# A change to a kernel

A Trainium2 kernel in raw Bass. Each change is traced through the code before it is run; then its result is given, and at the end why.

## The inputs

The reference program's inputs, by name, type and shape:

~~~text
L0_attn_query: float32 [1, 4096, 256]
L0_attn_Wq: float32 [256, 256]
L0_attn_bq: float32 [256]
L0_attn_Wk: float32 [256, 256]
L0_attn_bk: float32 [256]
L0_attn_Wv: float32 [256, 256]
L0_attn_bv: float32 [256]
L0_attn_Wo: float32 [256, 256]
L0_attn_bo: float32 [256]
L0_attn_gq: float32 [256]
L0_attn_betaq: float32 [256]
L0_attn_gk: float32 [256]
L0_attn_betak: float32 [256]
L0_attn_gv: float32 [256]
L0_attn_betav: float32 [256]
L0_attn_go: float32 [256]
L0_attn_betao: float32 [256]
L0_attn_scale: float32 []
L0_ffn_scale: float32 [256]
L0_ffn_centroids: float32 [8, 256]
L0_ffn_up_w: float32 [8, 256, 1024]
L0_ffn_down_w: float32 [8, 512, 256]
~~~

## The kernel

This version passes the check below. Parts that the changes do not touch are left out, as marked.

~~~python
from contextlib import ExitStack
import concourse.bass as bass
from concourse import mybir
ALU = mybir.AluOpType
ACT = mybir.ActivationFunctionType
AX = mybir.AxisListType
F32 = mybir.dt.float32
F32R = mybir.dt.float32r
BF16 = mybir.dt.bfloat16
I32 = mybir.dt.int32
U16 = mybir.dt.uint16
P = 128
N = 4096
D = 256
DC = D // P
NT = N // P
E = 8
HID = 512
HC = HID // P
ST = NT + E - 1
PAD = 16
CH = 4
CT = CH * P
NCH = NT // CH
YW = 3 * D + E
ROWA = 2 * D + 1
LN_EPS = 1e-5
RMS_EPS = 1e-6
G_, B_, BETA_, FS_, SCALE_ = 0, 8, 16, 24, 26
NV = 27
C_NEAR, C_TRI, C_PICK, C_SCAN, C_HEAD, C_SUM, C_END = 0, 384, 640, 896, 1024, 1152, 1280
def build(nc, x, wq, wk, wv, wo, vectors, centroids, up_w, down_w, consts, blocks, eye, out):
    with ExitStack() as ctx:
        sem = lambda name: ctx.enter_context(nc.semaphore(name))
        block_arena = [(nc.sbuf_base + 63) // 64 * 64]
        def place(name, shape, dt, at=None):
            size = 4 if dt in (F32, F32R, I32) else 2
            for n in shape[1:]:
                size *= n
            size = (size + 31) // 32 * 32
            if at is None:
                at = block_arena[0]
                block_arena[0] += size
            return nc.alloc_sbuf_tensor_at(name, shape, dt, offset=at), at
        up_sb, at_up = place("up_sb", [P, E, DC, 2 * HID], F32)
        down_sb, at_down = place("down_sb", [P, E, HC, D], F32)
        xs, _ = place("xs", [P, NT, D], F32, at=at_up)
        q_sp, _ = place("q_sp", [P, NT, D], BF16, at=at_up + 4 * NT * D)
        k_sp, _ = place("k_sp", [P, NT, D], BF16, at=at_up + 6 * NT * D)
        w_raw, _ = place("w_raw", [P, 4, DC, D], F32, at=at_down)
        diag, _ = place("diag", [P, 8, P], F32, at=at_down + 8192)
        w_cen, _ = place("w_cen", [P, DC, YW + D], F32, at=at_down + 12288)
        diag16, _ = place("diag16", [P, 3, 8, P], BF16, at=at_down + 20736)
        sgn_row, _ = place("sgn_row", [P, 4, D], F32, at=at_down + 26880)
        v_sp, at_v = place("v_sp", [P, PAD + NT + PAD, D], BF16)
        q_t, at_q = place("q_t", [P, DC, N], BF16)
        blk_tab, _ = place("blk_tab", [P, N], BF16)
# ... lines 58 to 62 left out
        wo_hi, _ = place("wo_hi", [P, DC, D], F32R)
        wo_lo, _ = place("wo_lo", [P, DC, D], F32R)
        thr, _ = place("thr", [P, 4 * D], F32)
        fs_row, _ = place("fs_row", [P, D], F32)
        b_row, _ = place("b_row", [P, 4 * D], BF16)
        b_pick, _ = place("b_pick", [P, P], BF16)
        xn, at_xn = zip(*[place(f"xn{k}", [P, D + 2], F32) for k in range(4)])
        x_hi, at_xh = zip(*[place(f"x_hi{k}", [P, DC, P], F32R) for k in range(2)])
        x_lo, at_xl = zip(*[place(f"x_lo{k}", [P, DC, P], F32R) for k in range(2)])
        junk = [place(f"junk{k}", [P, D], BF16)[0] for k in range(4)]
        sq, at_sq = zip(*[place(f"sq{k}", [P, D], F32) for k in range(2)])
        cst, _ = place("cst", [P, C_END], BF16)
        ident, _ = place("ident", [P, P], F32)
        ident16, _ = place("ident16", [P, P], BF16)
        ones16, _ = place("ones16", [P, P], BF16)
        mean_w, _ = place("mean_w", [P, P], F32)
        ones32, _ = place("ones32", [P, P], F32)
        zeros16, _ = place("zeros16", [P, CT], BF16, at=at_q)
        vec_raw, _ = place("vec_raw", [NV, P], F32, at=at_q + 1024)
        vc, _ = place("vc", [P, NV], F32)
        cen_raw, _ = place("cen_raw", [E, D], F32, at=at_q + 2048)
        small, _ = place("small", [P, 128], F32)
        b16, _ = place("b16", [P, 24], BF16)
        eps4, _ = place("eps4", [P, 4, 4], F32)
        half_neg, _ = place("half_neg", [P, 4], F32)
        st6, _ = place("st6", [P, 2, 6], F32)
        mv2, _ = place("mv2", [P, 2, 2], F32)
        mv, _ = place("mv", [P, NT, 2], F32)
        pw, _ = place("pw", [P, 6, 4], F32)
        pv, _ = place("pv", [P, 4], F32)
        rstd, _ = place("rstd", [P, NT], F32)
        nmr, _ = place("nmr", [P, NT], F32)
        rms, _ = place("rms", [P, NT], F32)
        ss, _ = place("ss", [P, NT, 4], F32)
        rs, _ = place("rs", [P, NT, 4], F32)
        nx, _ = place("nx", [P, NT], F32)
        ny, _ = place("ny", [P, E], F32)
        dots, _ = place("dots", [P, NT, E], F32)
        ra, _ = place("ra", [P, NT, E], F32, at=at_xh[0])
        rb, _ = place("rb", [P, NT, E], F32, at=at_xh[1])
        hot, _ = place("hot", [P, NT, E], F32, at=at_xl[0])
        hot16, _ = place("hot16", [P, NT, E], BF16)
        eidx, _ = place("eidx", [P, E], F32)
        lev, _ = place("lev", [P, NT], F32)
        rt, _ = place("rt", [P, 4, NT], F32)
        r8, _ = place("r8", [P, 6, E], F32)
        pos, _ = place("pos", [P, NT], I32)
        ids, _ = place("ids", [P, NT], I32)
        tile_no, _ = place("tile_no", [P, ST], F32)
        tcmp, _ = place("tcmp", [1, ST, E], F32)
        tex, _ = place("tex", [1, ST], F32)
        expert, _ = place("expert", [1, ST], I32)
        none, _ = place("none", [ST, P], I32)
        slot_id, _ = place("slot_id", [P, ST], I32)
# ... lines 117 to 120 left out
        sc16, _ = place("sc16", [P, D], BF16)
        sv_row, _ = place("sv_row", [P, D], F32, at=at_sq[0])
        m_f, _ = place("m_f", [P, D], F32, at=at_xl[1])
        m_hi, _ = place("m_hi", [P, D], BF16, at=at_sq[1])
        m_lo, _ = place("m_lo", [P, D], BF16, at=at_sq[1] + 2 * D)
        neg16, _ = place("neg16", [P, 2], BF16)
        thr2, _ = place("thr2", [P, 2], F32)
# ... lines 128 to 137 left out
        bank = [ctx.enter_context(nc.psum_tensor(f"bank{k}", [P, 512], F32)) for k in range(8)]
        rows_a = nc.dram_tensor("rows_a", (N, ROWA), F32, kind="Internal").ap()
        rows_s = nc.dram_tensor("rows_s", (N, D), BF16, kind="Internal").ap()
        slots = nc.dram_tensor("slots", (ST * P, 1), I32, kind="Internal").ap()
# ... lines 142 to 151 left out
        diag_made, rows_made, w_centred, w_high = sem("diag_made"), sem("rows_made"), sem("w_centred"), sem("w_high")
        setup_done, none_made, tables_made = sem("setup_done"), sem("none_made"), sem("tables_made")
        dve_n, pool_n = sem("dve_n"), sem("pool_n")
        group_n, aggr_done, norm_n, sq_done, out_n, fs_made, neg_made, rows_clear = sem("group_n"), sem("aggr_done"), sem("norm_n"), sem("sq_done"), sem("out_n"), sem("fs_made"), sem("neg_made"), sem("rows_clear")
        stats_done, rstd_done, xn_done, rms_put = sem("stats_done"), sem("rstd_done"), sem("xn_done"), sem("rms_put")
        xt_done, hi_done, lo_done = sem("xt_done"), sem("hi_done"), sem("lo_done")
        row_put = [sem(f"row_put{k}") for k in range(4)]
        qk_done, v_done, squared, qk_rs, v_rs = (sem("qk_done"), sem("v_done"), sem("squared"),
                                                     sem("qk_rs"), sem("v_rs"))
        spiked, dots_done, nx_done, st_n = sem("spiked"), sem("dots_done"), sem("nx_done"), sem("st_n")
        sums_done, qt_done, qt_kept = sem("sums_done"), sem("qt_done"), sem("qt_kept")
        hot_done, ranks_done, pos_done, none_put, id_put, ids_back = (
            sem("hot_done"), sem("ranks_done"), sem("pos_done"), sem("none_put"), sem("id_put"), sem("ids_back"))
        m_done, cvec_done, sv_done = sem("m_done"), sem("cvec_done"), sem("sv_done")
        at_done, at_spiked, wo_done, wo_sq, wo_rs, s_made = (sem("at_done"), sem("at_spiked"), sem("wo_done"),
                                                            sem("wo_sq"), sem("wo_rs"), sem("s_made"))
# ... lines 168 to 174 left out
        def after(eng, s, count):
            if not isinstance(count, int) or count > 0:
                eng.wait_ge(s, count)
        def tile_of(buffer, t):
            return buffer[:, bass.ds(t, 1), :].rearrange("p a n -> p (a n)")
        def chain(eng, s):
            count = [0]
            def step(ins):
                count[0] += 1
                ins.then_inc(s, 1)
                eng.wait_ge(s, count[0])
            return step
# ... lines 187 to 214 left out
        def _(pe):
# ... lines 216 to 231 left out
            for mark, where in ((1, 6), (2, 4)):
                pe.wait_ge(diag_made, mark)
                for h in range(2):
                    last = pe.matmul(bank[where + h][:, :], ones32[:, :], diag[:, 4 * h:4 * h + 4, :],
                                     start=True, stop=True)
                last.then_inc(rows_made, 1)
            pe.wait_ge(diag_made, 3)
            pe.matmul(bank[7][:, 0:D], ones32[:, :], diag[:, 0:2, :], start=True, stop=True)
            for c in range(DC):
                last = pe.matmul(bank[7][:, D:D + E], ones32[:, :], small[:, 64 + E * c:64 + E * c + E],
                                 start=(c == 0), stop=(c == DC - 1))
            last.then_inc(rows_made, 1)
            pe.wait_ge(diag_made, 4)
            for h in range(2):
                for part in range(3):
                    last = pe.matmul(bank[4 + h][32 * part:32 * part + 32, :], ones16[:, 0:32],
# ... lines 248 to 250 left out
            def transpose_x(k, i):
                t, s = k + 4 * i, k % 2
                pe.wait_ge(xn_done, t + 1)
                for c in range(DC):
                    last = pe.transpose(bank[s][:, c * P:(c + 1) * P], xn[k % 4][:, c * P:(c + 1) * P], ident[:, :])
                last.then_inc(xt_done, 1)
            def project(k, i):
                t, s = k + 4 * i, k % 2
                pe.wait_ge(lo_done, t + 1)
                after(pe, spiked, 3 * (t - 1))
                after(pe, dots_done, t - 1)
                for b, c0, c1, done in ((2 + s, 0, 2 * D, qk_done), (4 + s, 2 * D, YW, v_done)):
                    first = True
                    for left, right in ((x_hi, w_hi), (x_hi, w_lo), (x_lo, w_hi)):
                        for c in range(DC):
# ... lines 266 to 285 left out
            def step_a(k, i):
                if k < NT:
                    transpose_x(k, i)
                if 0 <= k - 1 < NT:
                    project(k - 1, i)
                if 0 <= k - 3 < NT:
                    accumulate(k - 3, i)
# ... lines 293 to 361 left out
            def turn_rows(k, i):
                s = k + 4 * i
                pe.wait_ge(got[k % 4], 32 * (k // 4 + i + 1))
                after(pe, ext_kept, s)
                for c in range(DC):
                    last = pe.transpose(bank[4][:, c * P:(c + 1) * P], row_a[k % 4][:, c * P:(c + 1) * P], ident[:, :])
                last.then_inc(ext_done, 1)
            def turn_hidden(k, i):
                s = k + 4 * i
                pe.wait_ge(act_done, s + 1)
                after(pe, eht_kept, s)
                for c in range(HC):
                    last = pe.transpose(bank[5][:, c * P:(c + 1) * P], e_act[k % 2][:, c * P:(c + 1) * P], ident[:, :])
                last.then_inc(eht_done, 1)
            def expert_up(k, i):
                s = k + 4 * i
                e = pe.value_load(expert[0:1, bass.ds(s, 1)], min_val=0, max_val=E - 1)
                pe.wait_ge(ext_kept, s + 1)
                after(pe, act_done, s)
                w = up_sb[:, bass.ds(e, 1), :, :].rearrange("p a c n -> p (a c) n")
                for half in (1, 0):
                    for c in range(DC):
                        last = pe.matmul(bank[2 + half][:, :], e_xt[k % 2][:, c, :],
                                         w[:, c, half * HID:(half + 1) * HID], start=(c == 0), stop=(c == DC - 1))
                    last.then_inc(up_done, 1)
            def expert_down(k, i):
                s = k + 4 * i
                e = pe.value_load(expert[0:1, bass.ds(s, 1)], min_val=0, max_val=E - 1)
                pe.wait_ge(eht_kept, s + 1)
                after(pe, z_done, s - 1)
                w = down_sb[:, bass.ds(e, 1), :, :].rearrange("p a c n -> p (a c) n")
                for c in range(HC):
                    last = pe.matmul(bank[k % 2][:, 0:D], e_ht[k % 2][:, c, :], w[:, c, :],
                                     start=(c == 0), stop=(c == HC - 1))
                last.then_inc(down_done, 1)
            def step_c(k, i):
                if k < ST:
                    turn_rows(k, i)
                if 0 <= k - 2 < ST:
                    expert_down(k - 2, i)
                if 0 <= k - 1 < ST:
                    turn_hidden(k - 1, i)
                if k < ST:
                    expert_up(k, i)
# ... lines 406 to 417 left out
        def _(act):
# ... lines 419 to 424 left out
            act.activation(wo_hi[:, :, :], w_cen[:, :, YW:YW + D], ACT.Copy).then_inc(w_high, 1)
            def normalize(k, i):
                t = k + 4 * i
                act.wait_ge(rstd_done, k // 4 + i + 1)
                act.wait_ge(x_loaded, 16 * (k // 4 + i + 1))
                if k >= 4:
                    act.wait_ge(xt_done, t - 3)
                    act.wait_ge(nx_done, t - 3)
                    act.wait_ge(row_put[k % 4], 16 * (k // 4 + i))
                act.activation(xn[k % 4][:, 0:D], tile_of(xs, t), ACT.Identity, bias=nmr[:, bass.ds(t, 1)],
                               scale=rstd[:, bass.ds(t, 1)]).then_inc(xn_done, 1)
            def step_a(k, i):
                t, s = k + 4 * i, k % 2
                if k < NT:
                    act.wait_ge(xt_done, t + 1)
                    act.activation(x_hi[s][:, :, :], bank[s][:, 0:D].rearrange("p (c n) -> p c n", c=DC),
                                   ACT.Copy).then_inc(hi_done, 1)
                if k + 1 < NT:
                    normalize(k + 1, i)
                if k >= 1:
                    u, su = t - 1, (k - 1) % 2
                    act.wait_ge(qk_done, u + 1)
                    for n in range(3):
                        if n == 2:
                            act.wait_ge(v_done, u + 1)
                        after(act, squared, 3 * (u - 1) + n + 1)
                        src = bank[2 + su][:, n * D:(n + 1) * D] if n < 2 else bank[4 + su][:, 0:D]
                        act.activation(junk[n][:, :], src, ACT.Square,
                                       accum_out=tile_of(ss, u)[:, n:n + 1]).then_inc(squared, 1)
                    act.wait_ge(sq_done, u + 1)
                    after(act, nx_done, u)
                    act.activation(junk[3][:, :], sq[su][:, :], ACT.Square,
                                   accum_out=nx[:, bass.ds(u, 1)]).then_inc(nx_done, 1)
                    act.wait_ge(rms_put, u + 1)
                    act.dma_start(rows_a[bass.ds(u * P, P), 0:D + 1],
                                  xn[(k - 1) % 4][:, 0:D + 1]).then_inc(row_put[(k - 1) % 4], 16)
            normalize(0, 0)
            for k in range(4):
# ... lines 463 to 468 left out
            def squares_out(k, i):
                c, s = k + 2 * i, k % 2
                for pair in range(2):
                    act.wait_ge(wo_done, 2 * c + pair + 1)
                    for n in range(2):
                        m = 2 * pair + n
                        after(act, wo_sq, CH * (c - 1) + m + 1)
                        act.activation(junk[m][:, :], bank[2 + 2 * s + pair][:, n * D:(n + 1) * D], ACT.Square,
                                       accum_out=ss_out(c, m)).then_inc(wo_sq, 1)
            def put_s(k, i):
                c, s = k + 2 * i, k % 2
                act.wait_ge(s_made, CH * (c + 1))
                act.dma_start(rows_s[bass.ds(c * CT, CT), :].rearrange("(t p) n -> p t n", p=P),
                              s_out[s][:, :, :]).then_inc(s_put[s], 16)
            def ss_out(c, n):
                return ss[:, bass.ds(c * CH + n, 1), 3:4].rearrange("p a b -> p (a b)")
# ... lines 485 to 521 left out
        def _(dve):
            V = nc.vector
# ... lines 524 to 530 left out
            def stats(k, i):
                t = k + 4 * i
                dve.wait_ge(x_loaded, 16 * (k // 4 + i + 1))
                V.bn_stats(st6[:, k % 2, :], tile_of(xs, t)).then_inc(st_n, 1)
                dve.wait_ge(st_n, t + 1)
                dve.sem_inc(dve_passed, 1)
                V.bn_aggr(mv2[:, k % 2, :], st6[:, k % 2, :]).then_inc(aggr_done, 1)
                dve.wait_ge(aggr_done, t + 1)
                V.tensor_copy(tile_of(mv, t), mv2[:, k % 2, :]).then_inc(stats_done, 1)
            dve.wait_ge(vec_turned, 1)
            step(V.tensor_copy(small[:, 48:64], bank[4][:, 64:80]))
            V.tensor_copy(vc[:, :], bank[4][:, 0:NV]).then_inc(vec_kept, 1)
            dve.wait_ge(vec_kept, 1)
            for c in range(DC):
# ... lines 545 to 582 left out
            dve.wait_ge(rows_made, 2)
            for h in range(2):
                V.tensor_copy(thr[:, 512 * h:512 * h + 512], bank[4 + h][:, :])
            V.tensor_tensor(diag[:, 0:2, :], eye8(ident, 2), spread(vc[:, FS_:FS_ + 2]), ALU.mult).then_inc(diag_made, 1)
            bm, bc = small[:, 104:108], small[:, 112:120]
            step(V.tensor_tensor(bm, small[:, 88:96:2], small[:, 89:96:2], ALU.add))
            step(V.tensor_tensor(bc.rearrange("p (a b) -> p a b", b=2),
# ... lines 590 to 597 left out
            for part in range(3):
                last = V.tensor_tensor(diag16[:, part, :, :], eye8(ident16, 8), spread(b16[:, 8 * part:8 * part + 8]),
                                       ALU.mult)
            last.then_inc(diag_made, 1)
            dve.wait_ge(rows_made, 3)
            V.tensor_copy(fs_row[:, :], bank[7][:, 0:D]).then_inc(fs_made, 1)
            step(V.tensor_copy(ny[:, :], bank[7][:, D:D + E]))
            dve.wait_ge(w_high, 2)
            V.tensor_tensor(w_lo[:, :, :], w_cen[:, :, 0:YW], w_hi[:, :, :].bitcast(F32), ALU.subtract)
# ... lines 607 to 615 left out
            def low_part(k, i):
                t, s = k + 4 * i, k % 2
                dve.wait_ge(hi_done, t + 1)
                V.tensor_tensor(x_lo[s][:, :, :], bank[s][:, 0:D].rearrange("p (c n) -> p c n", c=DC),
                                x_hi[s][:, :, :].bitcast(F32), ALU.subtract).then_inc(lo_done, 1)
            def spikes(k, i):
                t, s = k + 4 * i, k % 2
                dve.wait_ge(qk_rs, t + 1)
                r = tile_of(rs, t)
                V.scalar_tensor_tensor(tile_of(q_sp, t), bank[2 + s][:, 0:D], r[:, 0:1], thr[:, 0:D],
                                       ALU.mult, ALU.is_ge).then_inc(spiked, 1)
                V.scalar_tensor_tensor(tile_of(k_sp, t), bank[2 + s][:, D:2 * D], r[:, 1:2], thr[:, D:2 * D],
                                       ALU.mult, ALU.is_ge).then_inc(spiked, 1)
                dve.wait_ge(v_rs, t + 1)
                V.scalar_tensor_tensor(tile_of(v_sp, t + PAD), bank[4 + s][:, 0:D], r[:, 2:3], thr[:, 2 * D:3 * D],
                                       ALU.mult, ALU.is_ge).then_inc(spiked, 1)
                V.tensor_copy(tile_of(dots, t), bank[4 + s][:, D:D + E]).then_inc(dots_done, 1)
            def keep_qt(k, i):
                t = k + 4 * i
                dve.wait_ge(qt_done, t + 1)
                V.tensor_copy(q_t[:, :, bass.ds(t * P, P)],
                              bank[7][:, 0:P].bitcast(BF16).rearrange("p (c n) -> p c n", c=DC)).then_inc(qt_kept, 1)
            def step_a(k, i, ahead):
                if k < NT:
                    low_part(k, i)
                if 0 <= k - 1 < NT:
                    spikes(k - 1, i)
                if 0 <= k - 3 < NT:
                    keep_qt(k - 3, i)
                if ahead:
                    stats(k + 8, i)
# ... lines 647 to 653 left out
            dve.wait_ge(sums_done, NT)
            V.tensor_copy(sc16[:, :], bank[6][:, D:2 * D]).then_inc(m_done, 1)
            dve.wait_ge(sv_done, 1)
            dve.wait_ge(nx_done, NT)
            step(V.tensor_copy(sv_row[:, :], bank[7][:, 0:D]))
            step(V.scalar_tensor_tensor(m_f[:, :], bank[6][:, 0:D], 2.0, sv_row[:, :], ALU.mult, ALU.subtract))
            step(V.tensor_tensor(m_f[:, :].rearrange("p (c n) -> p c n", c=DC),
# ... lines 661 to 668 left out
            over_e = lambda m: m.unsqueeze(2).broadcast_to([P, NT, E])
            over_t = lambda m: m.unsqueeze(1).broadcast_to([P, NT, E])
            A, B, HOT = ra[:, :, :], rb[:, :, :], hot[:, :, :]
            dve.wait_ge(nx_done, NT)
            dve.wait_ge(dots_done, NT)
            dve.wait_ge(tables_made, 4)
            step(V.tensor_tensor(A, dots[:, :, :], over_e(rms[:, :]), ALU.mult))
            step(V.tensor_tensor(rt[:, 0, :], nx[:, :], rms[:, :], ALU.mult))
            step(V.tensor_tensor(rt[:, 0, :], rt[:, 0, :], rms[:, :], ALU.mult))
            step(V.scalar_tensor_tensor(A, A, -2.0, over_t(ny[:, :]), ALU.mult, ALU.add))
            step(V.tensor_tensor(A, A, over_e(rt[:, 0, :]), ALU.add))
            step(V.tensor_reduce(rt[:, 1, :], A, AX.X, ALU.min))
# ... lines 681 to 709 left out
            def attention_spikes(k, i):
                c, s = k + 2 * i, k % 2
                after(dve, wo_done, 2 * (c - 1))
                for h in range(DC):
                    dve.wait_ge(at_done, DC * c + h + 1)
                    V.tensor_scalar(a_sp[s][:, h, :], bank[h][:, :], scale, thr2[:, h:h + 1], ALU.mult,
                                    ALU.is_ge).then_inc(at_spiked, 1)
            def output_spikes(k, i):
                c, s = k + 2 * i, k % 2
                if k >= 2:
                    dve.wait_ge(s_put[s], 16 * (k // 2 + i))
                for pair in range(2):
                    dve.wait_ge(wo_rs, 2 * c + pair + 1)
                    for n in range(2):
                        tl = 2 * pair + n
                        V.scalar_tensor_tensor(s_out[s][:, tl, :], bank[2 + 2 * s + pair][:, n * D:(n + 1) * D],
                                               tile_of(rs, c * CH + tl)[:, 3:4], thr[:, 3 * D:4 * D],
                                               ALU.mult, ALU.is_ge).then_inc(s_made, 1)
# ... lines 728 to 768 left out
        def _(pool):
            G = nc.gpsimd
            step = chain(pool, pool_n)
            def held(s, count):
                after(pool, s, count)
                pool.sem_inc(pool_passed, 1)
            G.iota(none[:, :], [[0, P]], base=N, channel_multiplier=0).then_inc(none_made, 1)
            for n, val in enumerate((LN_EPS, RMS_EPS, D * LN_EPS, -1.0)):
                G.memset(eps4[:, n, :], val)
            step(G.memset(half_neg[:, :], -0.5))
            G.iota(ids[:, :], [[P, NT]], base=0, channel_multiplier=1).then_inc(tables_made, 1)
            G.iota(eidx[:, :], [[1, E]], base=E, channel_multiplier=0, allow_small_or_imprecise_dtypes=True).then_inc(tables_made, 1)
            G.iota(lev[:, :], [[P, NT]], base=0, channel_multiplier=0, allow_small_or_imprecise_dtypes=True).then_inc(tables_made, 1)
            G.iota(tile_no[:, :], [[1, ST]], base=0, channel_multiplier=0, allow_small_or_imprecise_dtypes=True).then_inc(tables_made, 1)
            pool.wait_ge(ld_c, 16 * 4)
            G.tensor_scalar(neg16[:, :], sum_rows[:, 0:2], -16.0, None, ALU.mult).then_inc(neg_made, 1)
            GROUP_STEPS = 6
            def group(g):
                def step(n, ins):
                    ins.then_inc(group_n, 1)
                    held(group_n, GROUP_STEPS * g + n)
                held(stats_done, 4 * (g + 1))
                m, v = (mv[:, bass.ds(4 * g, 4), n:n + 1].rearrange("p a b -> p (a b)") for n in range(2))
                into = lambda buffer: buffer[:, bass.ds(4 * g, 4)]
                t0, t1, t2, t3, t4, t5 = (pw[:, n, :] for n in range(6))
                step(1, G.tensor_tensor(t0, v, eps4[:, 0, :], ALU.add))
                step(2, G.tensor_tensor(t1, t0, half_neg[:, :], ALU.pow))
                G.tensor_copy(into(rstd), t1)
                step(3, G.tensor_tensor(t5, t1, m, ALU.mult))
                step(4, G.tensor_tensor(t2, t1, t1, ALU.mult))
                step(5, G.tensor_tensor(t3, t2, v, ALU.mult))
                step(6, G.tensor_tensor(t4, t3, eps4[:, 1, :], ALU.add))
                G.tensor_tensor(into(rms), t4, half_neg[:, :], ALU.pow)
                G.tensor_tensor(into(nmr), t5, eps4[:, 3, :], ALU.mult).then_inc(rstd_done, 1)
            def put_rms(k, i):
                t = k + 4 * i
                held(xn_done, t + 1)
                held(rstd_done, k // 4 + i + 1)
                G.tensor_copy(xn[k % 4][:, D:D + 1], rms[:, bass.ds(t, 1)]).then_inc(rms_put, 1)
            def norms(k, i):
                t = k + 4 * i
                for n, (a, b, ready) in enumerate(((0, 2, qk_rs), (2, 3, v_rs))):
                    held(squared, 3 * t + b)
                    G.tensor_tensor(pv[:, a:b], tile_of(ss, t)[:, a:b], eps4[:, 2, a:b], ALU.add).then_inc(norm_n, 1)
                    held(norm_n, 2 * t + n + 1)
                    G.tensor_tensor(tile_of(rs, t)[:, a:b], pv[:, a:b], half_neg[:, a:b], ALU.pow).then_inc(ready, 1)
            def scaled(k, i):
                t = k + 4 * i
                held(nx_done, t - 1)
                G.tensor_tensor(sq[k % 2][:, :], xn[k % 4][:, 0:D], fs_row[:, :], ALU.mult).then_inc(sq_done, 1)
            def step_a(k, i, ahead):
                if k >= 1:
                    norms(k - 1, i)
                if k < NT:
                    put_rms(k, i)
                    scaled(k, i)
                if ahead and k % 4 == 3:
                    group(k // 4 + i + 2)
            group(0)
            group(1)
            pool.wait_ge(fs_made, 1)
            for k in range(4):
                step_a(k, 0, True)
            with pool.Fori(0, NT // 4 - 3) as i:
                for k in range(4, 8):
                    step_a(k, i, True)
            for k in range(NT - 8, NT + 1):
                step_a(k, 0, False)
            def number(c0, c1):
                for t in range(c0, c1):
                    G.indirect_dma_start(slots, bass.IndirectOffsetOnAxis(ap=pos[:, t:t + 1], axis=0),
                                         ids[:, t:t + 1], None, bounds_check=ST * P - 1,
                                         oob_is_err=False).then_inc(id_put, 16)
            def norms_out(k, i):
                c = k + 2 * i
                for pair in range(2):
                    q = slice(2 * pair, 2 * pair + 2)
                    of = lambda buffer: buffer[:, bass.ds(c * CH + 2 * pair, 2), 3:4].rearrange("p a b -> p (a b)")
                    held(wo_sq, CH * c + 2 * pair + 2)
                    G.tensor_tensor(pv[:, q], of(ss), eps4[:, 2, q], ALU.add).then_inc(out_n, 1)
                    held(out_n, 2 * c + pair + 1)
                    G.tensor_tensor(of(rs), pv[:, q], half_neg[:, q], ALU.pow).then_inc(wo_rs, 1)
            for k in range(4):
                pool.wait_ge(row_put[k], 16 * NT // 4)
            pool.wait_ge(xt_done, NT)
            for k in range(4):
                G.memset(row_a[k][:, :], 0.0)
# ... lines 856 to 866 left out
            def gather(k, i):
                s = k + 4 * i
                held(o_done, s - 3)
                G.tensor_copy(from_id[k % 4][:, :], slot_id[:, bass.ds(s, 1)]).then_inc(from_n, 1)
                held(from_n, s + 1)
                for rows, table in ((row_a, rows_a), (row_s, rows_s)):
                    G.indirect_dma_start(rows[k % 4][:, :], None, table,
                                         bass.IndirectOffsetOnAxis(ap=from_id[k % 4][:, :], axis=0),
                                         bounds_check=N - 1, oob_is_err=False).then_inc(got[k % 4], 16)
            def scatter(k, i):
                s = k + 4 * i
                if k >= 4:
                    held(sent[k % 4], 16 * (k // 4 + i))
                G.tensor_copy(to_id[k % 4][:, :], slot_id[:, bass.ds(s, 1)]).then_inc(to_n, 1)
                held(to_n, s + 1)
                held(o_done, s + 1)
                G.indirect_dma_start(out, bass.IndirectOffsetOnAxis(ap=to_id[k % 4][:, :], axis=0),
                                     e_o[k % 4][:, :], None, bounds_check=N - 1,
                                     oob_is_err=False).then_inc(sent[k % 4], 16)
# ... lines 886 to 906 left out
_NAMES = {"x": "L0_attn_query", "wq": "L0_attn_Wq", "wk": "L0_attn_Wk", "wv": "L0_attn_Wv", "wo": "L0_attn_Wo",
          "centroids": "L0_ffn_centroids", "up_w": "L0_ffn_up_w", "down_w": "L0_ffn_down_w"}
_VECTORS = ["L0_attn_gq", "L0_attn_gk", "L0_attn_gv", "L0_attn_go", "L0_attn_bq", "L0_attn_bk", "L0_attn_bv",
# ... lines 910 to 912 left out
    def bias(dist):
        n = dist + 1
        level = 12 - np.floor(np.log2(n)).astype(np.int64)
        return np.where(n >= N - 1, 0, level)
# ... lines 917 to 947 left out
    return bits(consts), bits(blocks.transpose(1, 0, 2, 3).reshape(P, N)), np.eye(P, dtype=np.float32)
def kernel(**inputs):
# ... lines 950 to 961 left out
    args = [nc.dram_tensor(f"in_{k}", arrays[k].shape, _mybir.dt.from_np(arrays[k].dtype), kind="ExternalInput").ap()
            for k in order]
    out = nc.dram_tensor("out_x", (N, D), F32, kind="ExternalOutput").ap()
# ... lines 965 to 968 left out
~~~

## The check

Each version is built for the chip and then run in the instruction-level simulator with its race detector on. The run must end, and the outputs must be finite and agree with the reference within bounds. A version can fail by a data race, a semaphore race, a deadlock, NaN or inf, wrong values, a read of memory that it has not written, or a refusal by the build. The simulator fills memory that was never written with NaN and refuses most reads of bytes that still belong to an earlier tile.

## Change 1, to the kernel above

~~~diff
--- before.py
+++ after.py
@@ -63,14 +63,13 @@
         wo_hi, _ = place("wo_hi", [P, DC, D], F32R)
         wo_lo, _ = place("wo_lo", [P, DC, D], F32R)
         thr, _ = place("thr", [P, 4 * D], F32)
-        fs_row, _ = place("fs_row", [P, D], F32)
         b_row, _ = place("b_row", [P, 4 * D], BF16)
         b_pick, _ = place("b_pick", [P, P], BF16)
         xn, at_xn = zip(*[place(f"xn{k}", [P, D + 2], F32) for k in range(4)])
         x_hi, at_xh = zip(*[place(f"x_hi{k}", [P, DC, P], F32R) for k in range(2)])
         x_lo, at_xl = zip(*[place(f"x_lo{k}", [P, DC, P], F32R) for k in range(2)])
         junk = [place(f"junk{k}", [P, D], BF16)[0] for k in range(4)]
-        sq, at_sq = zip(*[place(f"sq{k}", [P, D], F32) for k in range(2)])
+        sq, at_sq = zip(*[place(f"sq{k}", [P, DC, P], F32) for k in range(2)])
         cst, _ = place("cst", [P, C_END], BF16)
         ident, _ = place("ident", [P, P], F32)
         ident16, _ = place("ident16", [P, P], BF16)
@@ -83,21 +82,20 @@
         cen_raw, _ = place("cen_raw", [E, D], F32, at=at_q + 2048)
         small, _ = place("small", [P, 128], F32)
         b16, _ = place("b16", [P, 24], BF16)
-        eps4, _ = place("eps4", [P, 4, 4], F32)
-        half_neg, _ = place("half_neg", [P, 4], F32)
+        eps3, _ = place("eps3", [P, 3], F32)
+        half_neg, _ = place("half_neg", [P, 2, 2], F32)
         st6, _ = place("st6", [P, 2, 6], F32)
         mv2, _ = place("mv2", [P, 2, 2], F32)
-        mv, _ = place("mv", [P, NT, 2], F32)
-        pw, _ = place("pw", [P, 6, 4], F32)
+        neg_mean, _ = place("neg_mean", [P, NT], F32)
+        inv_var, _ = place("inv_var", [P, NT], F32)
+        var_in, _ = place("var_in", [P, NT, 2], F32)
+        inv_std, _ = place("inv_std", [P, NT, 2], F32)
         pv, _ = place("pv", [P, 4], F32)
-        rstd, _ = place("rstd", [P, NT], F32)
         nmr, _ = place("nmr", [P, NT], F32)
-        rms, _ = place("rms", [P, NT], F32)
         ss, _ = place("ss", [P, NT, 4], F32)
         rs, _ = place("rs", [P, NT, 4], F32)
-        nx, _ = place("nx", [P, NT], F32)
         ny, _ = place("ny", [P, E], F32)
-        dots, _ = place("dots", [P, NT, E], F32)
+        dots, _ = place("dots", [P, NT, E + 1], F32)
         ra, _ = place("ra", [P, NT, E], F32, at=at_xh[0])
         rb, _ = place("rb", [P, NT, E], F32, at=at_xh[1])
         hot, _ = place("hot", [P, NT, E], F32, at=at_xl[0])
@@ -152,13 +150,12 @@
         diag_made, rows_made, w_centred, w_high = sem("diag_made"), sem("rows_made"), sem("w_centred"), sem("w_high")
         setup_done, none_made, tables_made = sem("setup_done"), sem("none_made"), sem("tables_made")
         dve_n, pool_n = sem("dve_n"), sem("pool_n")
-        group_n, aggr_done, norm_n, sq_done, out_n, fs_made, neg_made, rows_clear = sem("group_n"), sem("aggr_done"), sem("norm_n"), sem("sq_done"), sem("out_n"), sem("fs_made"), sem("neg_made"), sem("rows_clear")
+        group_n, aggr_done, norm_n, sq_done, out_n, neg_made, rows_clear = sem("group_n"), sem("aggr_done"), sem("norm_n"), sem("sq_done"), sem("out_n"), sem("neg_made"), sem("rows_clear")
         stats_done, rstd_done, xn_done, rms_put = sem("stats_done"), sem("rstd_done"), sem("xn_done"), sem("rms_put")
         xt_done, hi_done, lo_done = sem("xt_done"), sem("hi_done"), sem("lo_done")
         row_put = [sem(f"row_put{k}") for k in range(4)]
-        qk_done, v_done, squared, qk_rs, v_rs = (sem("qk_done"), sem("v_done"), sem("squared"),
-                                                     sem("qk_rs"), sem("v_rs"))
-        spiked, dots_done, nx_done, st_n = sem("spiked"), sem("dots_done"), sem("nx_done"), sem("st_n")
+        qk_done, v_done, squared, rs_done = sem("qk_done"), sem("v_done"), sem("squared"), sem("rs_done")
+        spiked, dots_done, var_n, st_n = sem("spiked"), sem("dots_done"), sem("var_n"), sem("st_n")
         sums_done, qt_done, qt_kept = sem("sums_done"), sem("qt_done"), sem("qt_kept")
         hot_done, ranks_done, pos_done, none_put, id_put, ids_back = (
             sem("hot_done"), sem("ranks_done"), sem("pos_done"), sem("none_put"), sem("id_put"), sem("ids_back"))
@@ -236,12 +233,10 @@
                                      start=True, stop=True)
                 last.then_inc(rows_made, 1)
             pe.wait_ge(diag_made, 3)
-            pe.matmul(bank[7][:, 0:D], ones32[:, :], diag[:, 0:2, :], start=True, stop=True)
             for c in range(DC):
                 last = pe.matmul(bank[7][:, D:D + E], ones32[:, :], small[:, 64 + E * c:64 + E * c + E],
                                  start=(c == 0), stop=(c == DC - 1))
             last.then_inc(rows_made, 1)
-            pe.wait_ge(diag_made, 4)
             for h in range(2):
                 for part in range(3):
                     last = pe.matmul(bank[4 + h][32 * part:32 * part + 32, :], ones16[:, 0:32],
@@ -259,6 +254,10 @@
                 pe.wait_ge(lo_done, t + 1)
                 after(pe, spiked, 3 * (t - 1))
                 after(pe, dots_done, t - 1)
+                pe.wait_ge(sq_done, t + 1)
+                for c in range(DC):
+                    pe.matmul(bank[4 + s][:, D + E:D + E + 1], sq[s][:, c, :], ones32[:, 0:1],
+                              start=(c == 0), stop=(c == DC - 1))
                 for b, c0, c1, done in ((2 + s, 0, 2 * D, qk_done), (4 + s, 2 * D, YW, v_done)):
                     first = True
                     for left, right in ((x_hi, w_hi), (x_hi, w_lo), (x_lo, w_hi)):
@@ -425,20 +424,23 @@
             act.activation(wo_hi[:, :, :], w_cen[:, :, YW:YW + D], ACT.Copy).then_inc(w_high, 1)
             def normalize(k, i):
                 t = k + 4 * i
-                act.wait_ge(rstd_done, k // 4 + i + 1)
+                act.wait_ge(rstd_done, k // 2 + 2 * i + 1)
                 act.wait_ge(x_loaded, 16 * (k // 4 + i + 1))
                 if k >= 4:
                     act.wait_ge(xt_done, t - 3)
-                    act.wait_ge(nx_done, t - 3)
                     act.wait_ge(row_put[k % 4], 16 * (k // 4 + i))
                 act.activation(xn[k % 4][:, 0:D], tile_of(xs, t), ACT.Identity, bias=nmr[:, bass.ds(t, 1)],
-                               scale=rstd[:, bass.ds(t, 1)]).then_inc(xn_done, 1)
+                               scale=inv_std[:, bass.ds(t, 1), 0:1].rearrange("p a b -> p (a b)")).then_inc(xn_done, 1)
             def step_a(k, i):
                 t, s = k + 4 * i, k % 2
                 if k < NT:
                     act.wait_ge(xt_done, t + 1)
                     act.activation(x_hi[s][:, :, :], bank[s][:, 0:D].rearrange("p (c n) -> p c n", c=DC),
                                    ACT.Copy).then_inc(hi_done, 1)
+                    for c in range(DC):
+                        last = act.activation(sq[s][:, c, :], bank[s][:, c * P:(c + 1) * P], ACT.Square,
+                                              scale=vc[:, FS_ + c:FS_ + c + 1])
+                    last.then_inc(sq_done, 1)
                 if k + 1 < NT:
                     normalize(k + 1, i)
                 if k >= 1:
@@ -451,10 +453,6 @@
                         src = bank[2 + su][:, n * D:(n + 1) * D] if n < 2 else bank[4 + su][:, 0:D]
                         act.activation(junk[n][:, :], src, ACT.Square,
                                        accum_out=tile_of(ss, u)[:, n:n + 1]).then_inc(squared, 1)
-                    act.wait_ge(sq_done, u + 1)
-                    after(act, nx_done, u)
-                    act.activation(junk[3][:, :], sq[su][:, :], ACT.Square,
-                                   accum_out=nx[:, bass.ds(u, 1)]).then_inc(nx_done, 1)
                     act.wait_ge(rms_put, u + 1)
                     act.dma_start(rows_a[bass.ds(u * P, P), 0:D + 1],
                                   xn[(k - 1) % 4][:, 0:D + 1]).then_inc(row_put[(k - 1) % 4], 16)
@@ -536,7 +534,14 @@
                 dve.sem_inc(dve_passed, 1)
                 V.bn_aggr(mv2[:, k % 2, :], st6[:, k % 2, :]).then_inc(aggr_done, 1)
                 dve.wait_ge(aggr_done, t + 1)
-                V.tensor_copy(tile_of(mv, t), mv2[:, k % 2, :]).then_inc(stats_done, 1)
+                m, v, into = mv2[:, k % 2, 0:1], mv2[:, k % 2, 1:2], tile_of(var_in, t)
+                V.tensor_scalar(into[:, 0:1], v, LN_EPS, None, ALU.add).then_inc(var_n, 1)
+                V.tensor_scalar(neg_mean[:, bass.ds(t, 1)], m, -1.0, None, ALU.mult)
+                dve.wait_ge(var_n, 2 * t + 1)
+                V.reciprocal(inv_var[:, bass.ds(t, 1)], into[:, 0:1]).then_inc(var_n, 1)
+                dve.wait_ge(var_n, 2 * t + 2)
+                V.tensor_scalar(into[:, 1:2], v, inv_var[:, bass.ds(t, 1)], RMS_EPS, ALU.mult,
+                                ALU.add).then_inc(stats_done, 1)
             dve.wait_ge(vec_turned, 1)
             step(V.tensor_copy(small[:, 48:64], bank[4][:, 64:80]))
             V.tensor_copy(vc[:, :], bank[4][:, 0:NV]).then_inc(vec_kept, 1)
@@ -583,7 +588,6 @@
             dve.wait_ge(rows_made, 2)
             for h in range(2):
                 V.tensor_copy(thr[:, 512 * h:512 * h + 512], bank[4 + h][:, :])
-            V.tensor_tensor(diag[:, 0:2, :], eye8(ident, 2), spread(vc[:, FS_:FS_ + 2]), ALU.mult).then_inc(diag_made, 1)
             bm, bc = small[:, 104:108], small[:, 112:120]
             step(V.tensor_tensor(bm, small[:, 88:96:2], small[:, 89:96:2], ALU.add))
             step(V.tensor_tensor(bc.rearrange("p (a b) -> p a b", b=2),
@@ -600,7 +604,6 @@
                                        ALU.mult)
             last.then_inc(diag_made, 1)
             dve.wait_ge(rows_made, 3)
-            V.tensor_copy(fs_row[:, :], bank[7][:, 0:D]).then_inc(fs_made, 1)
             step(V.tensor_copy(ny[:, :], bank[7][:, D:D + E]))
             dve.wait_ge(w_high, 2)
             V.tensor_tensor(w_lo[:, :, :], w_cen[:, :, 0:YW], w_hi[:, :, :].bitcast(F32), ALU.subtract)
@@ -620,16 +623,15 @@
                                 x_hi[s][:, :, :].bitcast(F32), ALU.subtract).then_inc(lo_done, 1)
             def spikes(k, i):
                 t, s = k + 4 * i, k % 2
-                dve.wait_ge(qk_rs, t + 1)
+                dve.wait_ge(rs_done, t + 1)
                 r = tile_of(rs, t)
                 V.scalar_tensor_tensor(tile_of(q_sp, t), bank[2 + s][:, 0:D], r[:, 0:1], thr[:, 0:D],
                                        ALU.mult, ALU.is_ge).then_inc(spiked, 1)
                 V.scalar_tensor_tensor(tile_of(k_sp, t), bank[2 + s][:, D:2 * D], r[:, 1:2], thr[:, D:2 * D],
                                        ALU.mult, ALU.is_ge).then_inc(spiked, 1)
-                dve.wait_ge(v_rs, t + 1)
                 V.scalar_tensor_tensor(tile_of(v_sp, t + PAD), bank[4 + s][:, 0:D], r[:, 2:3], thr[:, 2 * D:3 * D],
                                        ALU.mult, ALU.is_ge).then_inc(spiked, 1)
-                V.tensor_copy(tile_of(dots, t), bank[4 + s][:, D:D + E]).then_inc(dots_done, 1)
+                V.tensor_copy(tile_of(dots, t), bank[4 + s][:, D:D + E + 1]).then_inc(dots_done, 1)
             def keep_qt(k, i):
                 t = k + 4 * i
                 dve.wait_ge(qt_done, t + 1)
@@ -654,7 +656,6 @@
             dve.wait_ge(sums_done, NT)
             V.tensor_copy(sc16[:, :], bank[6][:, D:2 * D]).then_inc(m_done, 1)
             dve.wait_ge(sv_done, 1)
-            dve.wait_ge(nx_done, NT)
             step(V.tensor_copy(sv_row[:, :], bank[7][:, 0:D]))
             step(V.scalar_tensor_tensor(m_f[:, :], bank[6][:, 0:D], 2.0, sv_row[:, :], ALU.mult, ALU.subtract))
             step(V.tensor_tensor(m_f[:, :].rearrange("p (c n) -> p c n", c=DC),
@@ -669,12 +670,12 @@
             over_e = lambda m: m.unsqueeze(2).broadcast_to([P, NT, E])
             over_t = lambda m: m.unsqueeze(1).broadcast_to([P, NT, E])
             A, B, HOT = ra[:, :, :], rb[:, :, :], hot[:, :, :]
-            dve.wait_ge(nx_done, NT)
+            nx, rms = (m.rearrange("p t a -> p (t a)") for m in (dots[:, :, E:E + 1], inv_std[:, :, 1:2]))
             dve.wait_ge(dots_done, NT)
             dve.wait_ge(tables_made, 4)
-            step(V.tensor_tensor(A, dots[:, :, :], over_e(rms[:, :]), ALU.mult))
-            step(V.tensor_tensor(rt[:, 0, :], nx[:, :], rms[:, :], ALU.mult))
-            step(V.tensor_tensor(rt[:, 0, :], rt[:, 0, :], rms[:, :], ALU.mult))
+            step(V.tensor_tensor(A, dots[:, :, 0:E], over_e(rms), ALU.mult))
+            step(V.tensor_tensor(rt[:, 0, :], nx, rms, ALU.mult))
+            step(V.tensor_tensor(rt[:, 0, :], rt[:, 0, :], rms, ALU.mult))
             step(V.scalar_tensor_tensor(A, A, -2.0, over_t(ny[:, :]), ALU.mult, ALU.add))
             step(V.tensor_tensor(A, A, over_e(rt[:, 0, :]), ALU.add))
             step(V.tensor_reduce(rt[:, 1, :], A, AX.X, ALU.min))
@@ -773,67 +774,48 @@
                 after(pool, s, count)
                 pool.sem_inc(pool_passed, 1)
             G.iota(none[:, :], [[0, P]], base=N, channel_multiplier=0).then_inc(none_made, 1)
-            for n, val in enumerate((LN_EPS, RMS_EPS, D * LN_EPS, -1.0)):
-                G.memset(eps4[:, n, :], val)
-            step(G.memset(half_neg[:, :], -0.5))
+            G.memset(eps3[:, :], D * LN_EPS)
+            step(G.memset(half_neg[:, :, :], -0.5))
             G.iota(ids[:, :], [[P, NT]], base=0, channel_multiplier=1).then_inc(tables_made, 1)
             G.iota(eidx[:, :], [[1, E]], base=E, channel_multiplier=0, allow_small_or_imprecise_dtypes=True).then_inc(tables_made, 1)
             G.iota(lev[:, :], [[P, NT]], base=0, channel_multiplier=0, allow_small_or_imprecise_dtypes=True).then_inc(tables_made, 1)
             G.iota(tile_no[:, :], [[1, ST]], base=0, channel_multiplier=0, allow_small_or_imprecise_dtypes=True).then_inc(tables_made, 1)
             pool.wait_ge(ld_c, 16 * 4)
             G.tensor_scalar(neg16[:, :], sum_rows[:, 0:2], -16.0, None, ALU.mult).then_inc(neg_made, 1)
-            GROUP_STEPS = 6
-            def group(g):
-                def step(n, ins):
-                    ins.then_inc(group_n, 1)
-                    held(group_n, GROUP_STEPS * g + n)
-                held(stats_done, 4 * (g + 1))
-                m, v = (mv[:, bass.ds(4 * g, 4), n:n + 1].rearrange("p a b -> p (a b)") for n in range(2))
-                into = lambda buffer: buffer[:, bass.ds(4 * g, 4)]
-                t0, t1, t2, t3, t4, t5 = (pw[:, n, :] for n in range(6))
-                step(1, G.tensor_tensor(t0, v, eps4[:, 0, :], ALU.add))
-                step(2, G.tensor_tensor(t1, t0, half_neg[:, :], ALU.pow))
-                G.tensor_copy(into(rstd), t1)
-                step(3, G.tensor_tensor(t5, t1, m, ALU.mult))
-                step(4, G.tensor_tensor(t2, t1, t1, ALU.mult))
-                step(5, G.tensor_tensor(t3, t2, v, ALU.mult))
-                step(6, G.tensor_tensor(t4, t3, eps4[:, 1, :], ALU.add))
-                G.tensor_tensor(into(rms), t4, half_neg[:, :], ALU.pow)
-                G.tensor_tensor(into(nmr), t5, eps4[:, 3, :], ALU.mult).then_inc(rstd_done, 1)
+            def inverse_stds(pair):
+                held(stats_done, 2 * (pair + 1))
+                two = bass.ds(2 * pair, 2)
+                G.tensor_tensor(inv_std[:, two, :], var_in[:, two, :], half_neg[:, :, :], ALU.pow).then_inc(group_n, 1)
+                held(group_n, pair + 1)
+                G.tensor_tensor(nmr[:, two], inv_std[:, two, 0:1].rearrange("p a b -> p (a b)"), neg_mean[:, two],
+                                ALU.mult).then_inc(rstd_done, 1)
             def put_rms(k, i):
                 t = k + 4 * i
                 held(xn_done, t + 1)
-                held(rstd_done, k // 4 + i + 1)
-                G.tensor_copy(xn[k % 4][:, D:D + 1], rms[:, bass.ds(t, 1)]).then_inc(rms_put, 1)
+                G.tensor_copy(xn[k % 4][:, D:D + 1],
+                              inv_std[:, bass.ds(t, 1), 1:2].rearrange("p a b -> p (a b)")).then_inc(rms_put, 1)
             def norms(k, i):
                 t = k + 4 * i
-                for n, (a, b, ready) in enumerate(((0, 2, qk_rs), (2, 3, v_rs))):
-                    held(squared, 3 * t + b)
-                    G.tensor_tensor(pv[:, a:b], tile_of(ss, t)[:, a:b], eps4[:, 2, a:b], ALU.add).then_inc(norm_n, 1)
-                    held(norm_n, 2 * t + n + 1)
-                    G.tensor_tensor(tile_of(rs, t)[:, a:b], pv[:, a:b], half_neg[:, a:b], ALU.pow).then_inc(ready, 1)
-            def scaled(k, i):
-                t = k + 4 * i
-                held(nx_done, t - 1)
-                G.tensor_tensor(sq[k % 2][:, :], xn[k % 4][:, 0:D], fs_row[:, :], ALU.mult).then_inc(sq_done, 1)
+                held(squared, 3 * (t + 1))
+                G.tensor_tensor(pv[:, 0:3], tile_of(ss, t)[:, 0:3], eps3[:, :], ALU.add).then_inc(norm_n, 1)
+                held(norm_n, t + 1)
+                G.tensor_tensor(tile_of(rs, t)[:, 0:3], pv[:, 0:3], half_neg[:, :, :].rearrange("p a b -> p (a b)")[:, 0:3], ALU.pow).then_inc(rs_done, 1)
             def step_a(k, i, ahead):
                 if k >= 1:
                     norms(k - 1, i)
                 if k < NT:
                     put_rms(k, i)
-                    scaled(k, i)
-                if ahead and k % 4 == 3:
-                    group(k // 4 + i + 2)
-            group(0)
-            group(1)
-            pool.wait_ge(fs_made, 1)
+                if ahead and k % 2 == 1:
+                    inverse_stds(k // 2 + 2 * i + 3)
+            for pair in range(3):
+                inverse_stds(pair)
             for k in range(4):
                 step_a(k, 0, True)
             with pool.Fori(0, NT // 4 - 3) as i:
                 for k in range(4, 8):
                     step_a(k, i, True)
             for k in range(NT - 8, NT + 1):
-                step_a(k, 0, False)
+                step_a(k, 0, k < NT - 6)
             def number(c0, c1):
                 for t in range(c0, c1):
                     G.indirect_dma_start(slots, bass.IndirectOffsetOnAxis(ap=pos[:, t:t + 1], axis=0),
@@ -845,9 +827,9 @@
                     q = slice(2 * pair, 2 * pair + 2)
                     of = lambda buffer: buffer[:, bass.ds(c * CH + 2 * pair, 2), 3:4].rearrange("p a b -> p (a b)")
                     held(wo_sq, CH * c + 2 * pair + 2)
-                    G.tensor_tensor(pv[:, q], of(ss), eps4[:, 2, q], ALU.add).then_inc(out_n, 1)
+                    G.tensor_tensor(pv[:, q], of(ss), eps3[:, 0:2], ALU.add).then_inc(out_n, 1)
                     held(out_n, 2 * c + pair + 1)
-                    G.tensor_tensor(of(rs), pv[:, q], half_neg[:, q], ALU.pow).then_inc(wo_rs, 1)
+                    G.tensor_tensor(of(rs), pv[:, q], half_neg[:, 0, :], ALU.pow).then_inc(wo_rs, 1)
             for k in range(4):
                 pool.wait_ge(row_put[k], 16 * NT // 4)
             pool.wait_ge(xt_done, NT)
~~~

### Trace

1. Hunks in order.
- `fs_row` goes. `sq` becomes `[P, DC, P]`, same bytes.
- `eps4`, `mv`, `pw`, `rstd`, `rms`, `nx` go. `eps3`, `neg_mean`, `inv_var`, `var_in`, `inv_std` come. `half_neg` is `[P,2,2]`, `dots` has E+1 columns.
- Semaphores `fs_made`, `qk_rs`, `v_rs`, `nx_done` go. `rs_done`, `var_n` come.
- PE setup loses the `bank[7][:, 0:D]` matmul and `diag_made` 4. `project` gains a `sq_done` wait and two matmuls into column 264 of `bank[4 + s]`.
- ACT `normalize` changes its waits and scale. `step_a` gains two Squares from `bank[s]` and loses the `nx` Square.
- DVE `stats` computes variance terms. The fs diagonal, the `fs_row` copy and two `nx_done` waits go. `spikes` takes one wait, and the dots copy is 9 wide.
- Pool works per pair of tiles, `norms` does three columns at once, `scaled` goes.

2. Setup counts. DVE's removed fs diagonal was the third `diag_made`; `diag16` is now third. PE waits 3 once, then issues the `small` matmul and the `bank[4 + h]` ones. The `thr` copies out of those banks precede `diag16` on DVE, so overwriting stays ordered. PE's third `rows_made` no longer precedes `diag16`, but the printed DVE wait for 3 comes after it. Lines 590 to 597 are left out. The counts agree in the printed lines.

3. Who writes `vc[:, FS_ + c]` before ACT reads it? DVE, with `vec_kept`. PE waits `diag_made` 3, a later DVE instruction, before its first transpose, and ACT waits `xt_done` 1 before the Square. Ordered. Column 24+c holds chunk c with features on partitions, matching the transposed `bank[s]`.

4. Does the matmul compute the old `nx`? `sq[s][:, c, :]` is [128 features, 128 tokens] as lhsT and `ones32[:, 0:1]` is [128, 1]. Output is [128, 1], one sum per token over two chunks. Both operands are fp32 SBUF; output column 264 is inside the 512 of the bank.

5. Do the following `project` groups spoil column 264? Their first matmul in that bank has start set and covers columns 0 to 263. The Trainium skill's PSUM page says such a matmul clears bits over the bank, not data, and unwritten columns remain readable. The sum is already complete, and nothing later adds to column 264 before DVE copies it. It survives.

6. Column 264 across tiles. For t=2, `after(pe, dots_done, 1)` and `spiked` 3 cover tile 0's readers of `bank[4]`. For t=31 the values are 30 and 90, covering tile 29. DVE's copy waits `rs_done`, from Pool after `squared`, from ACT after `v_done`, which trails the column-264 matmuls on PE. Closed.

7. Slot reuse of `sq`. ACT writes `sq[0]` for tile 2 after `xt_done` 3. PE issues `project(0)` in step 1 and `transpose_x(2)` in step 2; matmuls complete in program order. The read of tile 0 is over. In the middle trip t=20 needs `xt_done` 21, after `project(18)`. At the end, `sv_row` and `m_hi` reuse these bytes after `sums_done` 32 and `sv_done`, PE signals later than `project(31)`. The removed DVE `nx_done` wait is thus covered.

8. Reuse of `bank[s]` now that ACT reads it longer. `transpose_x(2)` follows `project(0)`, which waits `lo_done` 1 and `sq_done` 1. Both readers are finished before PE overwrites.

9. Do the two readers overlap? ACT increments `hi_done` on the `x_hi` copy, then issues the Squares on `bank[s]`. DVE's `low_part` starts at `hi_done` t+1 and reads the same bank. Nothing orders these reads. No byte is written, so values and memory order are unaffected, yet the PSUM page says simultaneous ScalarE and VectorE reads of one bank and quadrant raise a collision on silicon. Whether the check's race detector counts two reads is not shown. This stays open as a hazard.

10. DVE `stats`. `var_n` goes to 1 (v+eps), wait 1, reciprocal, 2, wait 2, then v*inv_var+RMS_EPS with `stats_done`. For t=31 the waits are 63 and 64. Pointer scalar `inv_var` and `v` are [P,1] fp32 in SBUF. `neg_mean` carries no increment but precedes on the same strict FIFO engine the instruction that signals `stats_done`, with waits for later completions between. The formula equals the old rstd squared times v, plus RMS_EPS.

11. Pool pairs. Before the loop pairs 0,1,2 need 6 statistics. Step 1 does pair 3 (8 statistics), step 3 pair 4 (10), supplied by DVE steps 0 and 1 through `stats(k + 8)`. In Fori k=5,i=0 gives pair 5; k=7,i=4 gives 3+8+3=14. In the tail `k < NT - 6` is k<26, so k=25 gives 12+3=15. All 16 pairs once. The last needs `stats_done` 32, from DVE step 23.

12. ACT's wait `k // 2 + 2 * i + 1` is t//2+1: tile 6 needs 4, issued at Pool step 1. Pool step 1 waits `squared` 3 from ACT step 1 and `xn_done` 2 from ACT step 0; ACT reaches tile 6 in step 5. No cycle. PE `project(t)` waits `sq_done` t+1 from ACT step t, which beyond ACT's earlier steps needs only `transpose_x(t)`, already issued. No cycle there either.

13. `xn` reuse without `nx_done`. `scaled` was the Pool reader and is gone. Remaining readers are the transposes (`xt_done` t-3) and the row DMA (`row_put`). Column D is written by `put_rms` after `xn_done`, which ACT signals only after `row_put`. `inv_std` is complete before `put_rms` through `held(group_n, pair + 1)` and ACT's `rstd_done` wait.

14. `norms`: `squared` 3(t+1), `norm_n` t+1, `rs_done` t+1, once per tile. `eps3` and flattened `half_neg` both give three columns. `norms_out` takes two of each, still D*LN_EPS and -0.5. Pool touches no PSUM.

15. Routing. DVE reads `inv_std` after its own `dots_done`; earlier `rs_done` 32 orders it behind Pool's pair writes, held through `group_n`. The strided `rms` and `nx` views are [P, 32], and `dots[:, :, 0:E]` matches `A`. `ra` at `x_hi` bytes is ordered by `dots_done` behind `project(31)`.

16. Forecast. Counts, pairs, shapes and lifetimes close. The riskiest new access is the ACT Square of `bank[s]`: its write-after-read is closed by `pe.wait_ge(sq_done, t + 1)`, while its overlap with DVE's read in step 9 is the only remaining fault candidate. If the detector judges by bank even for reads, a data race is met first. Both being pure reads, a pass is likelier.

Verdict before the run: it passes the check (chance of passing: 66 in 100).

### Result

The version failed with a data race.

~~~text
PsumBankConflict: PSUM bank conflict (core 0): DVE READ(bank0) and the earlier Activation READ(bank0) both use PSUM bank 0, partitions 0-31, and nothing orders them: the earlier instruction is Activation instruction #10 and engine DVE is only synchronized with Activation instructions through #8.
Prior Instruction I-3223 : ACT Activation out=[dt.float32@sq0_85_set+128:[[256, 128], [1, 128]]] in=[dt.float32@bank0_set+128:[[512, 128], [1, 128]], 0, dt.float32@vc_95_set+25:[[27, 128], [1, 1]], 0] func=ActivationFunctionType.Square  update:S[sq_done]++1
Current Instruction I-4212 : DVE TensorTensor wait:S[hi_done]>=1 out=[dt.float32r@x_lo0_79_set:[[256, 128], [1, 256]]] in=[dt.float32@bank0_set:[[512, 128], [1, 256]], dt.float32@x_hi0_77_set:[[256, 128], [1, 256]]] op=AluOpType.subtract  update:S[lo_done]++1
~~~

## Trying a fix

Step 9 found this fault. DVE I-4212 is `low_part`, held only by `hi_done` 1, the increment of Activation #8; Activation #10, I-3223, is the second Square on bank 0. A repair can hold `low_part` until `sq_done` reaches t+1, keeping both PSUM reads.

~~~diff
--- before.py
+++ after.py
@@ -620,4 +620,5 @@
                 t, s = k + 4 * i, k % 2
                 dve.wait_ge(hi_done, t + 1)
+                dve.wait_ge(sq_done, t + 1)
                 V.tensor_tensor(x_lo[s][:, :, :], bank[s][:, 0:D].rearrange("p (c n) -> p c n", c=DC),
                                 x_hi[s][:, :, :].bitcast(F32), ALU.subtract).then_inc(lo_done, 1)
~~~

The last Square carries the increment and follows the `x_hi` copy and the first Square on ACT, so the new wait orders all three reads before DVE's, for both banks and every tile. Beyond ACT's earlier steps, those Squares need only `xt_done`, already signalled by PE, and no DVE result of that tile, so no cycle arises. The remaining risk is a second fault behind the first, in setup lines left out or in column 264. Chance of passing: 84 in 100.

The patched version failed with a data race.

~~~text
RaceCondition: Single-core race (core 0)
WRITE(pv_107) without proper synchronization with prior op READ(pv_107) which is Pool instruction #27, but this WRITE is only synchronized with Pool instructions through #26.
Prior Instruction I-5318 :  PL TensorTensor out=[dt.float32@rs_110_set+4:[[128, 128], [1, 3]]] in=[dt.float32@pv_107_set:[[4, 128], [1, 3]], dt.float32@half_neg_100_set:[[4, 128], [1, 3]]] op=AluOpType.pow  update:S[rs_done]++1
Current Instruction I-5324 :  PL TensorTensor out=[dt.float32@pv_107_set:[[4, 128], [1, 3]]] in=[dt.float32@ss_109_set+8:[[128, 128], [1, 3]], dt.float32@eps3_99_set:[[3, 128], [1, 3]]] op=AluOpType.add  update:S[norm_n]++1
~~~

### A second try, on top of the first

The first fault is gone: the bank 0 message no longer appears, so the added `sq_done` wait cured it, and a second fault now shows. Pool #27, I-5318, is tile 0's pow in `norms`, reading `pv` and raising `rs_done`. I-5324 is tile 1's add, rewriting `pv`. Pool waited `norm_n` 1, the increment of #26, but never `rs_done`; `squared` 6 comes from ACT and PE, whose waits for tile 1 need no `rs_done`. The change removed `scaled` and its `nx_done` wait and put all three columns into one step per tile. Later tiles have the same gap, since `project(t)` waits only for `spiked` of tile t-2. A repair can make the add of tile t wait for `rs_done` t, here in `norms`.

~~~diff
--- before.py
+++ after.py
@@ -799,4 +799,5 @@
                 t = k + 4 * i
                 held(squared, 3 * (t + 1))
+                held(rs_done, t)
                 G.tensor_tensor(pv[:, 0:3], tile_of(ss, t)[:, 0:3], eps3[:, :], ALU.add).then_inc(norm_n, 1)
                 held(norm_n, t + 1)
~~~

Each pow raises `rs_done` once, so count t means the previous tile's read of `pv` is complete; tile 0 skips the wait and the loop's count starts at 3. The awaited instruction is always earlier on Pool, so no cycle forms. `norms_out` reaches `pv` only behind `wo_sq`, which follows the spikes and so `rs_done` 32. `stats` reuses `mv2` behind later `st_n` waits. Another hidden race or a left-out line remains the risk. Chance of passing: 82 in 100.

The patched version passed the check.

The run confirms that both added waits together satisfy the check; the `rs_done` wait was not tested alone, and the patched version was not run on a chip. It cures both faults and gives up the overlap of `low_part` with the Squares. The forecast on `norms_out` rests partly on left-out lines. "waits only for `spiked`" is false: `project(t)` also waits `lo_done`, `dots_done` and `sq_done`. "removed `scaled` and its `nx_done` wait" opened nothing here: neither made the next tile's add wait for the previous tile's `pow`. The second try also names the wrong tiles. The message's `rs` offset 4 and `ss` offset 8 are tile 1's pow and tile 2's add, so the `norm_n` wait was for 2 and the `squared` wait for 9, which needs `rs_done` 1 but not `rs_done` 2. "Later tiles have the same gap" is false for the even tiles 0 to 24: in Pool step t+1 `inverse_stds` waits `group_n` for a Pool instruction later than tile t's pow, which covers it.

## Why change 1 failed

The rule for the first fault is in the Trainium skill's PSUM page: two engines must not use one bank and quadrant at once, reads included. In the kernel before the change the `x_hi` copy was ACT's only read of `bank[s]` before `low_part`, and `hi_done` covered it. If the reads overlap, that page reports `PSUM_COLLISION` (status 1004), with colliding reads mostly returning wrong data (this kernel on a chip: not run).

The rule for the second fault, as the check applies it, is that a compute instruction that overwrites a buffer needs a wait or an explicit drain that covers the last earlier compute instruction's read of it, on the same engine too. Whether a chip would meet this second fault was not run. Before the change `norms` worked in two column parts. The wait on `norm_n` for one part's add, a later Pool instruction than the other part's pow, covered that pow before its columns were rewritten. With one part per tile, the wait on `norm_n` precedes the pow. The `group_n` wait of `inverse_stds` still covers the pow of an even tile up to 24, but nothing covers the pow of an odd tile such as tile 1, nor any from tile 25 on, before the next tile's add.

The trace in hindsight. Step 9 found the first pair: "Nothing orders these reads." It then claimed that values are unaffected since no byte is written. That is wrong: the PSUM page measures ScalarE-read against VectorE-read as a collision that corrupts data. Its doubt whether the check counts two reads was fair, but no ground to leave the pair open.

Step 16 then weighed the stated hazard as unlikely to fail, on the ground of "Both being pure reads".

Step 14 passed `norms` on counts and shapes without asking what orders one tile's write of `pv[:, 0:3]` behind the previous tile's `pow` reading it. The run with the `low_part` wait alone failed there, so step 16's "the only remaining fault candidate" was false. The printed step loops and waits were enough to find this pair before the run. Step 16's claim that lifetimes close was false for the same reason. The patched version, with waits at both places, passed.

To carry over. When a change adds a ScalarE or VectorE read of a PSUM bank after the instruction whose semaphore releases the other engine, check that the other engine also waits for the added read: two reads of one bank and quadrant by different engines collide as a write would. When a change merges steps that share a scratch buffer, check which wait covers the last read before the next write; the merged steps may have supplied it.
